# A change to a kernel

A Trainium2 kernel in raw Bass. Each change is traced through the code before it is run; then its result is given, and at the end why.

## The inputs

From the reference program:

~~~python
kernel_name = 'mk_cond_seq_d2_seqx_r8_58cd03'
~~~

The reference program's inputs, by name, type and shape:

~~~text
x: float32 [2, 512, 128]
cond_1024: float32 [2, 128]
L0_cond_ln1_g: float32 [128]
L0_cond_ln1_b: float32 [128]
L0_cond_ln2_g: float32 [128]
L0_cond_ln2_b: float32 [128]
L0_cond_ada_w: float32 [128, 768]
L0_cond_ada_b: float32 [768]
L0_cond_grid_wq: float32 [128, 128]
L0_cond_grid_wk: float32 [128, 128]
L0_cond_grid_wv: float32 [128, 128]
L0_cond_grid_wo: float32 [128, 128]
L0_cond_reg_wq: float32 [128, 128]
L0_cond_reg_wk: float32 [128, 128]
L0_cond_reg_wv: float32 [128, 128]
L0_cond_reg_wo: float32 [128, 128]
L0_cond_ent_wq: float32 [128, 128]
L0_cond_ent_wk: float32 [128, 128]
L0_cond_ent_wv: float32 [128, 128]
L0_cond_ent_wo: float32 [128, 128]
L0_cond_sem_wq: float32 [128, 128]
L0_cond_sem_wk: float32 [128, 128]
L0_cond_sem_wv: float32 [128, 128]
L0_cond_sem_wo: float32 [128, 128]
L0_cond_fus_wg: float32 [512, 4]
L0_cond_fus_bg: float32 [4]
L0_cond_fus_wo: float32 [128, 128]
L0_cond_ffn_w1: float32 [128, 512]
L0_cond_ffn_w2: float32 [512, 128]
L0_cond_ffn_w3: float32 [128, 512]
L1_cond_norm_g: float32 [128]
L1_cond_norm_b: float32 [128]
L1_cond_Wq: float32 [128, 128]
L1_cond_bq: float32 [128]
L1_cond_Wk: float32 [128, 128]
L1_cond_bk: float32 [128]
L1_cond_Wv: float32 [128, 128]
L1_cond_bv: float32 [128]
L1_cond_emb_W: float32 [128, 256]
L1_cond_emb_b: float32 [256]
L1_cond_sn_g: float32 [128]
L1_cond_sn_b: float32 [128]
L1_cond_out_W: float32 [128, 128]
L1_cond_out_b: float32 [128]
~~~

## The kernel

This version passes the check below. Parts that the changes do not touch are left out, as marked.

~~~python
from contextlib import ExitStack
import concourse.bass as bass
from concourse import mybir
F32 = mybir.dt.float32
BF16 = mybir.dt.bfloat16
ALU = mybir.AluOpType
ACT = mybir.ActivationFunctionType
AX = mybir.AxisListType
P = 128
B, S, D = 2, 512, 128
T = B * S
NT = T // P
QT = S // P
H, DH = 16, 8
G = 4
NG = H // G
F = 512
FT = F // P
SCALE = 1.0 / DH ** 0.5
TERMS = 6
DATA = TERMS * DH
MROW = 64
OUTS = 16 * 2 * 3
LOADS = 16 * (2 + 1)
ROWS = MROW + 3 * G
STEPS = 2 * B * NG
VW = 32
WARM = 20
LOOPED = STEPS // 4 - 1
C_GAIN, C_BIAS, C_NG, C_NB, C_BK, C_COND, C_ADA, C_END = 0, 3, 6, 7, 8, 9, 11, 17
A_W, A_GW, A_ID, A_HM, A_LM, A_END = 17, 17 + 768, 17 + 1024, 17 + 1152, 17 + 1280, 17 + 1304
R_G, R_BQ, R_BV, R_OB, R_COND, R_FB, R_END = 0, 256, 384, 512, 640, 896, 900
W_WO, W_FWO, W_FWG, W_W1, W_W3, W_W2, W_QV, W_K, W_OUT, W_END = (
    0, 512, 640, 656, 1168, 1680, 2192, 2448, 2576, 2704)
T_AT = (8, 11, 18, 22)
def program(nc, x, pk_a, pk_b, pk_c, rows, cst_bf, stk_c, stk_o, out):
    ctx = ExitStack()
    with ctx:
        def sb(name, shape, dt=F32):
            return ctx.enter_context(nc.sbuf_tensor(name, shape, dt))
        def sem(name):
            return ctx.enter_context(nc.semaphore(name))
        qk_dram = [[nc.dram_tensor(f"qk_{t}{s}", [B * NG, G, DH, TERMS, S], BF16).ap() for s in "kq"] for t in "gs"]
        x_sb = sb("x_sb", [P, NT, D])
        pa = sb("pa", [P, A_END])
        wb = sb("wb", [P, 1536])
        wc = sb("wc", [P, W_END])
        rw = sb("rw", [P, R_END])
        cb = sb("cb", [P, 2 * P], BF16)
# ... lines 50 to 98 left out
        kx = kvf[:, 8448:9472].rearrange("p (b s) -> p b s", b=B)
        u_sb = a_buf.rearrange("p n g s -> p (n g s)").rearrange("p (f b s) -> p f b s", f=FT, b=B)
        kt_sb = prod[:, 0:1024].rearrange("p (t d) -> p t d", t=NT)
        qT_sb = prod[:, 1024:2048].rearrange("p (b s) -> p b s", b=B)
# ... lines 103 to 114 left out
        OUT_BANKS = ((0, 1, 4), (2, 3, 6), (0, 1, 4), (0, 1, 7))
        OW = D + 4
        LAST = ((0, 1, 7), (2, 3, 4))
        ps = ctx.enter_context(nc.psum_tensor("ps", [P, 8, 512], F32))
        def bank(i):
            return ps[:, i, :]
        names = """warm_in warmed x0_in x1_in pa_in wqk_in wb_in wo_in wc_in rw_in cst_in grid0_out sem0_out grid1_out sem1_out kv_moved out_done
# ... lines 122 to 125 left out
          woT woT_sb fold_mm fold_sb oT oT_sb p_mm logits gate_exp x1_step
          var2 rstd2 xh2_ready xT2 nx2 h_mm h_tanh h_v u_ready y_mm x2_done
          var3 rstd3 xh3_ready xT3 nx3 qv_mm k_mm q_max qv_ready q_exp k_max k_exp kt_mm kt_sb ctx_mm ctx_sb qT qT_sb
          yl_mm var4 rstd4 xh4_ready xT4 h4 h4_tanh u4 z_mm o_ready gb_ready""".split()
        sm = {n: sem(n) for n in names}
# ... lines 131 to 133 left out
        def chainer(eng, s):
            count = [0]
            def link(ins):
                count[0] += 1
                ins.then_inc(s, 1)
                eng.wait_ge(s, count[0])
            return link
# ... lines 141 to 143 left out
        def _(sp):
# ... lines 145 to 154 left out
            sp.dma_start(cb[:, :], cst_bf).then_inc(sm["cst_in"], 16)
            sp.dma_start(wc[:, 0:W_W1], pk_c[:, 0:W_W1]).then_inc(sm["wo_in"], 16)
            sp.dma_start(wc[:, W_W1:W_END], pk_c[:, W_W1:W_END]).then_inc(sm["wc_in"], 16)
            def parts_out(i):
                b, n = i // 4, i % 4
                ty, side = n // 2, n % 2
                dst = qk_dram[ty][side].rearrange("(b g) h d j q -> b (g h d) j q", b=B)[b]
                runs = ((5, 1, 0), (3, 2, 0), (0, 3, 0)) if side else ((0, 3, 0), (3, 2, 1), (5, 1, 2))
                for k, (j0, c, first) in enumerate(runs):
                    sp.wait_ge(sm[f"part{k + 1}"], i + 1)
                    src = parts_mem[:, n, first:first + (c if side else 1), b, :]
                    sp.dma_start(dst[:, j0:j0 + c, :], src if side else src.broadcast_to([P, c, S])) \
                        .then_inc(qk_out[ty][b], 16)
            def load(u, bg):
                for side in range(2):
                    src = qk_dram[u % 2][side].rearrange("n h d j q -> n (d j) h q")
                    sp.dma_start(stk[0:DATA, u, side, :, :], src[bass.ds(bg, 1)].rearrange("o r h q -> (o r) h q")) \
                        .then_inc(load_done[u], 16)
                sp.dma_start(stk[MROW:ROWS, u, 1, :, :].rearrange("r h q -> r (h q)"), stk_o[:, G * S:2 * G * S]) \
                    .then_inc(load_done[u], 16)
            def max_rows(step, u):
                sp.wait_ge(sm["mt_evac"], step + 1)
                sp.dma_start(stk[MROW:ROWS, u, 1, :, :],
                             mrow[:, u % 2, :].unsqueeze(1).broadcast_to([3 * G, G, S])).then_inc(m_done[u], 16)
            def neighbours():
                sp.wait_ge(sm["tok_act"], 3 * NT)
                for slot, to, at, edge, tile_to, tile_at in ((0, 1, 0, 0, 1, 0), (2, 0, 1, P - 1, 0, 1)):
                    far = P - 1 - edge
                    end = (NT - 1) * (edge > 0)
                    for dst, src in ((kv[to:to + P - 1, slot], kv[at:at + P - 1, 1]),
                                     (kv[edge:edge + 1, slot, :, tile_to:tile_to + NT - 1],
                                      kv[far:far + 1, 1, :, tile_at:tile_at + NT - 1]),
                                     (kv[edge:edge + 1, slot, :, end], kv[edge:edge + 1, 1, :, end])):
                        sp.dma_start(dst, src).then_inc(sm["kv_moved"], 16)
# ... lines 189 to 204 left out
            def steps(it, last):
                for u in range(4):
                    n = 4 * it + u
                    if not (last and u == 3):
                        max_rows(n + 1, (u + 1) % 4)
                    if not last:
                        sp.wait_ge(sm["a_free"], 2 + 4 * (n + 1))
                        load(u, 2 * (it + 1) + u // 2)
# ... lines 213 to 221 left out
        def _(gp):
            link = chainer(gp, sm["gp_chain"])
            link(gp.memset(mhalf[:, :], -0.5))
            def inv_std(k, eps, t0, t1, var, ready):
                gp.wait_ge(*var)
                link(gp.tensor_scalar(rstd[:, k, t0:t1], mv[:, k, t0:t1, 1], eps, None, ALU.add))
                gp.tensor_tensor(rstd[:, k, t0:t1], rstd[:, k, t0:t1], mhalf[:, t0:t1], ALU.pow).then_inc(ready, 1)
# ... lines 229 to 235 left out
            def spread_v(u, bg):
                gp.tensor_copy(vb[:, u, :, :, 0:DH].rearrange("p k h (o c) -> p o k h c", o=1),
                               vc[:, u % 2, bass.ds(bg, 1)].rearrange("p o k (h c) -> p o k h c", h=G)).then_inc(v_done[u], 1)
# ... lines 239 to 283 left out
            for b in range(B):
                inv_std(2, 1e-5, QT * b, QT * (b + 1), (sm["var3"], b + 1), sm["rstd3"])
                t = slice(QT * b, QT * (b + 1))
                gp.wait_ge(sm["x2_done"], b + 1)
                gp.tensor_tensor(xgb[:, t, :], x_sb[:, t, :], cgb[:, b:b + 1, :].broadcast_to([P, QT, D]), ALU.add) \
                    .then_inc(sm["gb_ready"], 1)
            for b in range(B):
                inv_std(3, 1e-5, QT * b, QT * (b + 1), (sm["var4"], b + 1), sm["rstd4"])
        def max_evac(act, step, par):
            act.wait_ge(sm["mt_ready"], step + 1)
            act.activation(mrow[:, par, :], bank(7)[0:3 * G, 0:S // 2].bitcast(BF16), ACT.Copy).then_inc(sm["mt_evac"], 1)
        @block.scalar
        def _(act):
# ... lines 297 to 339 left out
            def o_evac(n):
                act.wait_ge(sm["a_free"], 4 * n + 2)
                act.wait_ge(sm["ot_ready"], n + 1)
                act.activation(oev[:, :], bank(6), ACT.Copy).then_inc(sm["o_evac"], 1)
            def steps(it, last):
                for u in range(4):
                    n = 4 * it + u
                    for kt in range(QT):
                        act.wait_ge(sm["a_free"], 4 * n + kt + 1)
                        for p in range(2):
                            act.wait_ge(sm["st_ready"], 8 * n + 2 * kt + p + 1)
                            act.activation(a_buf[:, kt % 2, 2 * p:2 * p + 2, :], ps[:, 2 + 2 * p:4 + 2 * p, :], ACT.Exp) \
                                .then_inc(sm["st_free"], 1)
                            if kt == 0 and p == 1:
                                o_evac(n)
                            if kt == 2 and p == 0 and not (last and u == 3):
                                max_evac(act, n + 1, (u + 1) % 2)
                        if last and u == 0 and kt == 1:
                            act.wait_ge(sm["loc_soft"], 1)
                            act.activation(ls[:, :], ls[:, :], ACT.Exp).then_inc(sm["loc_exp"], 1)
            def gate_exp(k):
                act.wait_ge(sm["logits"], k + 1)
                act.activation(gate[:, k], gate[:, k], ACT.Exp).then_inc(sm["gate_exp"], 1)
# ... lines 363 to 369 left out
            def nx2(b):
                act.wait_ge(sm["xT2"], b + 1)
                act.activation(nT[:, b, :], bank((5, 0)[b]), ACT.Identity, scale=ga[:, 1, b:b + 1],
                               bias=ba[:, 1, b:b + 1]).then_inc(sm["nx2"], 1)
            def h_tanh(b, f):
                n = FT * b + f
                act.wait_ge(sm["h_mm"], n + 1)
                if n >= 2:
                    act.wait_ge(sm["h_v"], n - 1)
                act.activation(th[:, n % 2], bank(2 + 2 * (n % 2)), ACT.Tanh, scale=0.5).then_inc(sm["h_tanh"], 1)
            def nx3(b):
                act.wait_ge(sm["xT3"], b + 1)
                act.activation(nT[:, b, :], bank(LAST[b][0]), ACT.Identity, scale=pa[:, C_NG:C_NG + 1],
                               bias=pa[:, C_NB:C_NB + 1]).then_inc(sm["nx3"], 1)
            def k_exp(b):
                act.wait_ge(sm["k_max"], b + 1)
                act.activation(kx[:, b, :], bank(LAST[b][2]), ACT.Exp, bias=ksm[:, b, 2:3],
                               accum_out=ksm[:, b, 3:4]).then_inc(sm["k_exp"], 1)
            def q_exp(b):
                act.wait_ge(sm["q_max"], b + 1)
                qb = q_sb[:, QT * b:QT * (b + 1), :]
                act.activation(qb, qb, ACT.Exp).then_inc(sm["q_exp"], 1)
            def k_copy(b):
                act.wait_ge(sm["kt_mm"], b + 1)
                act.activation(kt_sb[:, QT * b:QT * (b + 1), :], bank(LAST[b][2]).rearrange("p (t d) -> p t d", t=QT),
                               ACT.Copy).then_inc(sm["kt_sb"], 1)
            def q_copy(b):
                act.wait_ge(sm["qT"], b + 1)
                act.activation(qT_sb[:, b, :], bank(LAST[b][0]), ACT.Copy).then_inc(sm["qT_sb"], 1)
            def h4(b):
                act.wait_ge(sm["xT4"], b + 1)
                act.activation(hT[:, b, :], bank(LAST[b][0]), ACT.Identity, scale=ga[:, 2, b:b + 1],
                               bias=ba[:, 2, b:b + 1]).then_inc(sm["h4"], 1)
                act.wait_ge(sm["h4"], b + 1)
                act.activation(t4[:, b, :], hT[:, b, :], ACT.Tanh, scale=0.5).then_inc(sm["h4_tanh"], 1)
            def o_copy(t):
                act.wait_ge(sm["oT"], t + 1)
                act.activation(oT_sb[:, t % QT], bank(5 + t % 2 * 2).rearrange("p (i c) -> p i c", i=4), ACT.Copy) \
                    .then_inc(sm["oT_sb"], 1)
# ... lines 409 to 439 left out
        def _(dve):
            link = chainer(dve, sm["dve_chain"])
            def stats(k, t, src):
                link(dve.bn_stats(bst[:, t, :], src))
                return dve.bn_aggr(mv[:, k, t, :], bst[:, t, :])
            def normalise(k, t, dst, src):
                return dve.tensor_scalar(dst, src, mv[:, k, t, 0:1], rstd[:, k, t:t + 1], ALU.subtract, ALU.mult)
# ... lines 447 to 493 left out
            def row_max(step, r, par):
                dve.wait_ge(sm["s_ready"], 16 * step + r + 1)
                dve.tensor_reduce(mneg[:, par, r:r + 1], bank(r % 2), AX.X, ALU.max, negate=True) \
                    .then_inc(sm["s_max"], 1)
# ... lines 498 to 514 left out
            def o_inv(n):
                t7 = bank(7).rearrange("p (n c) -> p n c", c=VW)
                dve.wait_ge(sm["ot_ready"], n + 2)
                dve.reciprocal(orec[:, :].unsqueeze(2), t7[:, :, DH:DH + 1]).then_inc(sm["o_rec"], 1)
            def o_norm(n, ty, slot):
                t4d = bank(7).rearrange("p (q h c) -> p q h c", q=QT, c=VW)
                dve.wait_ge(sm["o_rec"], n + 1)
                dst = o_sb[:, ty, :, bass.ds(slot, 1), :].rearrange("p q o (h d) -> p q (o h) d", d=DH)
                inv = orec[:, :].rearrange("p (q h) -> p q h", q=QT).unsqueeze(3).broadcast_to([P, QT, G, DH])
                dve.tensor_tensor(dst, t4d[:, :, :, 0:DH], inv, ALU.mult).then_inc(sm["o_norm"], 1)
            def fold():
                dve.wait_ge(sm["fold_mm"], 1)
                for i, n, bk in ((0, 3, 6), (3, 1, 7)):
                    src = bank(bk)[:, 0:n * (D + 4)].rearrange("p (i c) -> p i c", i=n)
                    for b in range(B):
                        dve.tensor_tensor(wop[:, b, i:i + n, 0:D], src[:, :, 0:D],
                                          gr[:, b:b + 1, 0:D].broadcast_to([P, n, D]), ALU.mult)
                    ins = dve.tensor_copy(wop[:, :, i:i + n, D:D + 4],
                                          src[:, :, D:D + 4].unsqueeze(1).broadcast_to([P, B, n, 4]))
                ins.then_inc(sm["fold_sb"], 1)
                dve.wait_ge(sm["fold_sb"], 1)
                dve.memset(bank(6), 1.0).then_inc(sm["primed"], 1)
            for step in range(2):
                for r in range(4 * G):
                    row_max(step, r, step)
                    if step == 1 and r < 5:
                        split(0, 0, r)
                    if step == 0 and r == 8:
                        fold()
            def steps(it, last):
                for u in range(4):
                    n = 4 * it + u
                    ahead = not (last and u >= 2)
                    for kt in range(QT):
                        for r in range(4 * kt, 4 * kt + 4):
                            if ahead:
                                row_max(n + 2, r, u % 2)
                            if r < 5 and not (last and u == 3):
                                split(n + 1, (u + 1) % 2, r)
                            if r == 4:
                                o_inv(n)
                            if r == 5:
                                o_norm(n, (u + 1) % 2, 2 * it + (u + 1) // 2)
                            if last and 16 * (u - 2) + r in T_AT:
                                t = T_AT.index(16 * (u - 2) + r)
                                dve.wait_ge(sm["oT"], t + 1)
                                dve.tensor_copy(oT_sb[:, t], bank(t % 2).rearrange("p (i c) -> p i c", i=4)) \
                                    .then_inc(sm["oT_sb"], 1)
                            if last and (u, r) in ((0, 11), (0, 15), (1, 3), (1, 7)):
                                c = NT * H // 4 * (2 * u + (r % 8 == 7 or r == 15))
                                dve.wait_ge(sm["loc_sum"], 1)
                                dve.reciprocal(lsm[:, :, c:c + NT * H // 4], lsm[:, :, c:c + NT * H // 4]) \
                                    .then_inc(sm["loc_inv"], 1)
            def gate_logits(k):
                g, g3 = gate[:, k], gate_3[:, k]
                b0, _, b3 = OUT_BANKS[k]
                dve.wait_ge(sm["p_mm"], 2 * (k + 1))
                first3 = ps[:, b0:b0 + 2, 0:3 * OW].rearrange("p j (i c) -> p j c i", i=3)
                fourth = bank(b3)[:, 0:2 * OW].rearrange("p (j c) -> p j c", j=2)
                dve.tensor_reduce(g, first3[:, :, D:OW, :], AX.X, ALU.add)
                link(dve.tensor_tensor(g3, fourth[:, :, D:OW], rw[:, R_FB:R_FB + 4].unsqueeze(1).broadcast_to([P, 2, 4]),
                                       ALU.add))
                link(dve.tensor_tensor(g, g, g3, ALU.add))
                link(dve.tensor_reduce(gate_r[:, k, 0], g, AX.X, ALU.max))
                dve.tensor_tensor(g, g, gate_r[:, k, 0].unsqueeze(2).broadcast_to([P, 2, 4]), ALU.subtract) \
                    .then_inc(sm["logits"], 1)
            def x1_pair(k):
                g = gate[:, k]
                dve.wait_ge(sm["gate_exp"], k + 1)
                link(dve.tensor_reduce(gate_r[:, k, 1], g, AX.X, ALU.add))
                link(dve.reciprocal(gate_r[:, k, 1], gate_r[:, k, 1]))
                link(dve.tensor_tensor(g, g, gate_r[:, k, 1].unsqueeze(2).broadcast_to([P, 2, 4]), ALU.mult))
                for m in range(8):
                    j, i = m % 2, m // 2
                    t = 2 * k + j
                    if m >= 2:
                        dve.wait_ge(sm["x1_step"], 8 * k + m - 1)
                    src = bank(OUT_BANKS[k][j])[:, OW * i:OW * i + D] if i < 3 else \
                        bank(OUT_BANKS[k][2])[:, OW * j:OW * j + D]
                    dve.scalar_tensor_tensor(x_sb[:, t, :], src, g[:, j, i:i + 1], x_sb[:, t, :], ALU.mult, ALU.add) \
                        .then_inc(sm["x1_step"], 1)
            def norm_stats(k, b, src, ready, done=0):
                for t in range(done, QT):
                    ins = dve.bn_stats(bst[:, QT * b + t, :], src[:, t, :])
                link(ins)
                for t in range(QT):
                    ins = dve.bn_aggr(mv[:, k, QT * b + t, :], bst[:, QT * b + t, :])
                ins.then_inc(ready, 1)
            def xhat(k, b, src, var, inv, ready):
                dve.wait_ge(inv, b + 1)
                dve.wait_ge(var, b + 1)
                for t in range(QT):
                    normalise(k, QT * b + t, xh[:, QT * b + t, :], src[:, t, :]).then_inc(ready, 1)
            def tiles(b):
                return x_sb[:, QT * b:QT * (b + 1), :]
            def early_stats2(b):
                dve.wait_ge(sm["x1_step"], 16 * b + 8)
                for t in range(2):
                    dve.bn_stats(bst[:, QT * b + t, :], tiles(b)[:, t, :])
            def stats2(b):
                dve.wait_ge(sm["x1_step"], 16 * (b + 1))
                norm_stats(1, b, tiles(b), sm["var2"], done=2)
            def xh2(b):
                xhat(1, b, tiles(b), sm["var2"], sm["rstd2"], sm["xh2_ready"])
            with dve.Fori(0, LOOPED) as it:
                steps(it, False)
            l5 = ls[:, :].rearrange("p (n c) -> p n c", n=5)
            dve.wait_ge(sm["loc_scores"], 1)
            link(dve.tensor_tensor(lsm[:, :, :], l5[:, 0:4:3, :], l5[:, 1:5:3, :], ALU.max))
            dve.tensor_tensor(lsm[:, 0, :], lsm[:, 0, :], l5[:, 2, :], ALU.max).then_inc(sm["loc_max"], 1)
            steps(LOOPED, True)
            def ffn(b, f):
                n = FT * b + f
                dve.wait_ge(sm["h_tanh"], n + 1)
                dve.scalar_tensor_tensor(hv[:, n % 2], th[:, n % 2], 1.0, bank(2 + 2 * (n % 2)), ALU.add, ALU.mult) \
                    .then_inc(sm["h_v"], 1)
                dve.wait_ge(sm["h_v"], n + 1)
                dve.tensor_tensor(u_sb[:, f, b, :], hv[:, n % 2], bank(3 + 2 * (n % 2)), ALU.mult).then_inc(sm["u_ready"], 1)
            def x2(b):
                dve.wait_ge(sm["y_mm"], b + 1)
                hb = xh[:, QT * b:QT * (b + 1), :]
                link(dve.tensor_tensor(hb, bank(6).rearrange("p (t d) -> p t d", t=QT),
                                       gr[:, b:b + 1, D:2 * D].broadcast_to([P, QT, D]), ALU.mult))
                dve.tensor_tensor(tiles(b), tiles(b), hb, ALU.add).then_inc(sm["x2_done"], 1)
                dve.wait_ge(sm["x2_done"], b + 1)
                norm_stats(2, b, tiles(b), sm["var3"])
            def xh3(b):
                xhat(2, b, tiles(b), sm["var3"], sm["rstd3"], sm["xh3_ready"])
            def k_max(b):
                k = ksm[:, b, :]
                dve.wait_ge(sm["k_mm"], b + 1)
                link(dve.tensor_reduce(k[:, 0:1], bank(LAST[b][2]), AX.X, ALU.max))
                link(dve.tensor_tensor(k[:, 1:2], k[:, 0:1], pa[:, C_BK:C_BK + 1], ALU.add))
                dve.tensor_tensor(k[:, 2:3], pa[:, C_BK:C_BK + 1], k[:, 1:2], ALU.subtract).then_inc(sm["k_max"], 1)
            def heads(b):
                return q_sb[:, QT * b:QT * (b + 1), :].rearrange("p t (h d) -> p (t h) d", d=DH)
            def q_max(b):
                dve.wait_ge(sm["qv_mm"], b + 1)
                x0 = LAST[b][0]
                qv = ps[:, x0:x0 + 2, :].rearrange("p n (t c) -> p (n t) c", t=2)
                link(dve.tensor_tensor(q_sb[:, QT * b:QT * (b + 1), :], qv[:, :, 0:D],
                                       rw[:, R_BQ:R_BQ + P].unsqueeze(1).broadcast_to([P, QT, D]), ALU.add))
                link(dve.tensor_reduce(qmx[:, b, :], heads(b), AX.X, ALU.max))
                dve.tensor_tensor(heads(b), heads(b), qmx[:, b, :].unsqueeze(2).broadcast_to([P, QT * H, DH]), ALU.subtract) \
                    .then_inc(sm["q_max"], 1)
                dve.tensor_tensor(v_sb[:, QT * b:QT * (b + 1), :], qv[:, :, D:2 * D],
                                  rw[:, R_BV:R_BV + P].unsqueeze(1).broadcast_to([P, QT, D]), ALU.add) \
                    .then_inc(sm["qv_ready"], 1)
            def q_sums(b):
                dve.wait_ge(sm["q_exp"], b + 1)
                link(dve.tensor_reduce(qsm[:, b, :], heads(b), AX.X, ALU.add))
                link(dve.reciprocal(qsm[:, b, :], qsm[:, b, :]))
            def context(b):
                dve.wait_ge(sm["k_exp"], b + 1)
                link(dve.reciprocal(ksm[:, b, 4:5], ksm[:, b, 3:4]))
                dve.wait_ge(sm["ctx_mm"], b + 1)
                dve.scalar_tensor_tensor(ctx_sb[:, b, :], bank(LAST[b][1])[:, 0:D], ksm[:, b, 4:5], hmask, ALU.mult, ALU.mult) \
                    .then_inc(sm["ctx_sb"], 1)
            def stats4(b):
                dve.wait_ge(sm["yl_mm"], b + 1)
                yb = xh[:, QT * b:QT * (b + 1), :]
                link(dve.tensor_tensor(yb.rearrange("p t (h d) -> p (t h) d", d=DH),
                                       bank(LAST[b][2]).rearrange("p (g d) -> p g d", d=DH),
                                       qsm[:, b, :].unsqueeze(2).broadcast_to([P, QT * H, DH]), ALU.mult))
                norm_stats(3, b, yb, sm["var4"])
            def xh4(b):
                xhat(3, b, xh[:, QT * b:QT * (b + 1), :], sm["var4"], sm["rstd4"], sm["xh4_ready"])
            def silu4(b):
                dve.wait_ge(sm["h4_tanh"], b + 1)
                dve.scalar_tensor_tensor(t4[:, b, :], t4[:, b, :], 1.0, hT[:, b, :], ALU.add, ALU.mult) \
                    .then_inc(sm["u4"], 1)
            def result(b):
                dve.wait_ge(sm["z_mm"], b + 1)
                dve.wait_ge(sm["gb_ready"], b + 1)
                hb = xh[:, QT * b:QT * (b + 1), :]
                link(dve.tensor_tensor(hb, bank(LAST[b][1]).rearrange("p (t d) -> p t d", t=QT),
                                       cgh[:, b:b + 1, :].broadcast_to([P, QT, D]), ALU.mult))
                dve.tensor_tensor(tiles(b), hb, xgb[:, QT * b:QT * (b + 1), :], ALU.add).then_inc(sm["o_ready"], 1)
            gate_logits(0)
            o_inv(STEPS)
            o_norm(STEPS, 1, B * NG)
            x1_pair(0)
            gate_logits(1)
            early_stats2(0)
            x1_pair(1)
            stats2(0)
            gate_logits(2)
            xh2(0)
            x1_pair(2)
            early_stats2(1)
            ffn(0, 0)
            gate_logits(3)
            x1_pair(3)
            ffn(0, 1)
            ffn(0, 2)
            stats2(1)
            ffn(0, 3)
            xh2(1)
            x2(0)
            ffn(1, 0)
            ffn(1, 1)
            xh3(0)
            ffn(1, 2)
            k_max(0)
            q_max(0)
            ffn(1, 3)
            q_sums(0)
            x2(1)
            context(0)
            xh3(1)
            stats4(0)
            k_max(1)
            xh4(0)
            q_max(1)
            silu4(0)
            q_sums(1)
            result(0)
            context(1)
            stats4(1)
            xh4(1)
            silu4(1)
            result(1)
        def ffn_out(pe, b, at):
            pe.wait_ge(sm["u_ready"], FT * (b + 1))
            if b > 0:
                pe.wait_ge(sm["x2_done"], b)
            for t in at:
                for f in range(FT):
                    ins = pe.matmul(bank(6)[:, P * t:P * (t + 1)], u_sb[:, f, b, P * t:P * (t + 1)],
                                    wc[:, W_W2 + P * f:W_W2 + P * (f + 1)], start=f == 0, stop=f == FT - 1)
            if at[-1] == QT - 1:
                ins.then_inc(sm["y_mm"], 1)
        @block.tensor
        def _(pe):
            pe.sem_inc(sm["ot_ready"], 1)
            pe.sem_inc(sm["a_free"], 2)
            pe.wait_ge(sm["warm_in"], 1)
            for _ in range(WARM):
                ins = pe.matmul(bank(0), parts_mem[:, 0, 0, 0, 0:P], parts_mem[:, 0, 0, 0, :], start=True, stop=True)
            ins.then_inc(sm["warmed"], 1)
            pe.wait_ge(sm["pa_in"], 16)
            pe.wait_ge(sm["silb_ready"], 1)
            for j in range(6):
                ins = pe.matmul(bank(2)[:, 2 * j:2 * j + 2], pa[:, A_W + P * j:A_W + P * (j + 1)], sil[:, 2, :],
                                start=True, stop=True)
            ins.then_inc(sm["ada_mm"], 1)
            def transposes(bk, src, dst, ready, base):
                for t in range(QT):
                    pe.wait_ge(ready, base + t + 1)
                    ins = pe.transpose(bank(bk)[:, P * t:P * (t + 1)], src[:, base + t, :], ident)
                ins.then_inc(dst, 1)
            for b in range(B):
                transposes(b, xh1, sm["xT1"], sm["xh1_ready"], QT * b)
            for b in range(B):
                ins = pe.matmul(bank(3)[:, 256 * b:256 * (b + 1)], silb[:, b, :], pa[:, A_GW:A_GW + 256],
                                start=True, stop=True)
            ins.then_inc(sm["gr_mm"], 1)
            def qk_product(i):
                b, n = i // 4, i % 4
                pe.wait_ge(sm["nx_ready"], b + 1)
                if i >= 4:
                    pe.wait_ge(sm["resid1"], i - 3)
                pe.matmul(bank(4 + n), wb[:, P * n:P * (n + 1)], nxb[:, b, :], start=True, stop=True).then_inc(sm["qk_mm"], 1)
            def token_product(j, halves=(0, 1)):
                dst = bank(2 + j % 4)
                if halves[0] == 0:
                    if j == 0:
                        pe.wait_ge(sm["ga_ready"], 1)
                    elif j == 1:
                        pe.wait_ge(sm["gr_ready"], 1)
                    elif j < 4:
                        pe.wait_ge(sm["resid1"], 3 + j)
                    else:
                        done = j - 3
                        pe.wait_ge(sm["tok_act"], 2 * min(done, NT) + max(done - NT, 0))
                b, q = j % NT // QT, j % QT
                side, c = (nxb, 512 * (1 + j // NT)) if j < 2 * NT else (nxs, 1280)
                for half in halves:
                    ins = pe.matmul(dst[:, 256 * half:256 * (half + 1)], side[:, b, P * q:P * (q + 1)],
                                    wb[:, c + 256 * half:c + 256 * (half + 1)], start=True, stop=True)
                if halves[-1] == 1 or j >= 2 * NT:
                    ins.then_inc(sm["tok_mm"], 1)
            def token_unit(k):
                if k < 24:
                    token_product(4 + k // 2, (k % 2,))
                else:
                    token_product(k - 8, (0,))
            pe.wait_ge(sm["wqk_in"], 16)
            for i in range(6):
                qk_product(i)
            pe.wait_ge(sm["wb_in"], 16)
            for j in range(2):
                token_product(j)
                qk_product(6 + j)
            for j in range(2, 4):
                token_product(j)
            def wo_transposes():
                pe.wait_ge(sm["wo_in"], 16)
                for i in range(4):
                    ins = pe.transpose(bank(7)[:, P * i:P * (i + 1)], wc[:, W_WO + P * i:W_WO + P * (i + 1)], ident)
                ins.then_inc(sm["woT"], 1)
            def fold():
                pe.wait_ge(sm["woT_sb"], 1)
                for i in range(4):
                    dst = bank(6 + i // 3)[:, (D + 4) * (i % 3):(D + 4) * (i % 3 + 1)]
                    pe.matmul(dst[:, 0:D], woT_sb[:, i, :], wc[:, W_FWO:W_FWO + D], start=True, stop=True)
                    ins = pe.matmul(dst[:, D:D + 4], woT_sb[:, i, :], wc[:, W_FWG + 4 * i:W_FWG + 4 * (i + 1)],
                                    start=True, stop=True)
                ins.then_inc(sm["fold_mm"], 1)
            def score(u, r, step):
                h, q = r // QT, r % QT
                dst = bank(r % 2)
                if step is not None:
                    pe.wait_ge(sm["s_max"], 16 * step + r - 1)
                ins = pe.matmul(dst, stk[:, u, 1, h, P * q:P * (q + 1)], stk[:, u, 0, h, :], start=True, stop=u % 2 == 1)
                if u % 2 == 0:
                    ins = pe.matmul(dst[:, P * q:P * (q + 1)], ident_b, diag_b, start=False, stop=True)
                ins.then_inc(sm["s_ready"], 1)
            def score_t(u, kt, h, step):
                if h % 2 == 0:
                    pe.wait_ge(sm["st_free"], 8 * step + 2 * kt + h // 2 + 1)
                dst = bank(2 + h)
                ins = pe.matmul(dst, stk[:, u, 0, h, P * kt:P * (kt + 1)], stk[:, u, 1, h, :], start=True, stop=u % 2 == 1)
                if u % 2 == 0:
                    ins = pe.matmul(dst[:, P * kt:P * (kt + 1)], ident_b, diag_b, start=False, stop=True)
                if h % 2 == 1:
                    ins.then_inc(sm["st_ready"], 1)
            def weighted(u, kt, step, half):
                if half == 0:
                    pe.wait_ge(sm["st_free"], 2 + 8 * step + 2 * kt + 2)
                    if kt == 0:
                        pe.wait_ge(sm["o_evac"], step + 1)
                q = slice(S // 2 * half, S // 2 * (half + 1))
                for h in range(G):
                    ins = pe.matmul(bank(6)[VW * h:VW * (h + 1), q], vb[:, u, kt, h, :],
                                    a_buf[:, kt % 2, h, q], start=kt == 0 and half == 0, stop=kt == QT - 1 and half == 1)
                if half == 1:
                    ins.then_inc(sm["a_free"], 1)
            def o_back(n):
                pe.wait_ge(sm["mt_evac"], n + 1)
                pe.wait_ge(sm["o_evac"], n + 1)
                for q in range(QT):
                    ins = pe.transpose(bank(7)[:, P * q:P * (q + 1)], oev[:, P * q:P * (q + 1)], ident)
                ins.then_inc(sm["ot_ready"], 1)
            def max_t(step, par, normed):
                pe.wait_ge(sm["m_split"], step + 1)
                if normed is not None:
                    pe.wait_ge(sm["o_norm"], normed)
                for q in range(QT):
                    ins = pe.transpose(bank(7)[0:3 * G, P // 2 * q:P // 2 * (q + 1)].bitcast(BF16),
                                       mprt[:, par, q].rearrange("p c h -> p (c h)"), ident_b)
                ins.then_inc(sm["mt_ready"], 1)
            pe.wait_ge(sm["cst_in"], 48)
            pe.wait_ge(sm["nxs_ready"], 2)
            pe.wait_ge(sm["gr_ready"], 1)
            for step in range(2):
                pe.wait_ge(load_done[step], LOADS)
                for r in range(4 * G):
                    score(step, r, step if 16 * step + r >= 2 else None)
                    token_unit(16 * step + r)
                    if step == 0 and r == 3:
                        wo_transposes()
                    if step == 0 and r == 7:
                        fold()
                    if step == 1 and r == 8:
                        pe.wait_ge(sm["fold_sb"], 1)
                        max_t(0, 0, None)
            pe.wait_ge(m_done[0], 16)
            pe.wait_ge(sm["tok_act"], 4 * NT)
            for h in range(G):
                score_t(0, 0, h, 0)
            def out_t(t):
                b, q = t // QT, t % QT
                if t == 0:
                    pe.wait_ge(sm["loc_out"], 1)
                    pe.wait_ge(sm["s_max"], 16 * STEPS)
                elif t == QT:
                    pe.wait_ge(sm["o_norm"], STEPS + 1)
                elif t not in (1, QT + 1):
                    pe.wait_ge(sm["oT_sb"], t - 1)
                def tile(ty):
                    first = b * NG + 1
                    return o_sb[:, ty, q, first:first + NG, :].rearrange("p g c -> p (g c)")
                srcs = [tile(0), o_loc[:, 0, t, :], o_loc[:, 1, t, :], tile(1)]
                for i, src in enumerate(srcs):
                    ins = pe.transpose(bank((t % 2, 5 + t % 2 * 2)[b])[:, P * i:P * (i + 1)], src, ident)
                ins.then_inc(sm["oT"], 1)
            def steps(it, last):
                for u in range(4):
                    n = 4 * it + u
                    ahead = not (last and u >= 2)
                    w = (u + 2) % 4
                    for kt in range(QT):
                        if kt == 0 and ahead:
                            pe.wait_ge(load_done[w], LOADS * (it + 1 + (u >= 2)))
                        more = not (last and u == 3 and kt == 3)
                        if kt == 3 and more:
                            pe.wait_ge(m_done[(u + 1) % 4], 16 * (it + 1 + (u == 3)))
                        def st(h):
                            if more and kt < 3:
                                score_t(u, kt + 1, h, n)
                            elif more:
                                score_t((u + 1) % 4, 0, h, n + 1)
                        def s(i):
                            if ahead:
                                score(w, 4 * kt + i, n + 2)
                            elif 16 * (u - 2) + 4 * kt + i in T_AT:
                                out_t(T_AT.index(16 * (u - 2) + 4 * kt + i))
                        s(0)
                        st(0)
                        st(1)
                        s(1)
                        if kt == 0:
                            pe.wait_ge(v_done[u], it + 1)
                        weighted(u, kt, n, 0)
                        if kt == 1 and not (last and u == 3):
                            max_t(n + 1, (u + 1) % 2, n + 1)
                        s(2)
                        st(2)
                        st(3)
                        s(3)
                        weighted(u, kt, n, 1)
                        if kt == 0:
                            o_back(n)
            with pe.Fori(0, LOOPED) as it:
                steps(it, False)
            steps(LOOPED, True)
            def out_product(t):
                k, j = t // 2, t % 2
                pe.wait_ge(sm["oT_sb"], (QT, QT, NT, NT)[k])
                if k == 1:
                    pe.wait_ge(sm["o_evac"], STEPS + 1)
                elif k >= 2:
                    pe.wait_ge(sm["x1_step"], 8 if k == 2 else 24)
                for i in range(4):
                    bk, c = (OUT_BANKS[k][j], OW * i) if i < 3 else (OUT_BANKS[k][2], OW * j)
                    ins = pe.matmul(bank(bk)[:, c:c + OW], oT_sb[:, t % QT, i, :], wop[:, t // QT, i, :],
                                    start=True, stop=True)
                ins.then_inc(sm["p_mm"], 1)
            def h_products(b, f):
                n = FT * b + f
                pe.wait_ge(sm["nx2"], b + 1)
                if n >= 2:
                    pe.wait_ge(sm["u_ready"], n - 1)
                for k, w in enumerate((W_W1, W_W3)):
                    ins = pe.matmul(bank(2 + 2 * (n % 2) + k), wc[:, w + P * f:w + P * (f + 1)], nT[:, b, :],
                                    start=True, stop=True)
                ins.then_inc(sm["h_mm"], 1)
            def kqv(b):
                x0, x1, x2 = LAST[b]
                pe.wait_ge(sm["nx3"], b + 1)
                pe.wait_ge(sm["nx2"], B)
                pe.matmul(bank(x2), wc[:, W_K:W_K + D], nT[:, b, :], start=True, stop=True).then_inc(sm["k_mm"], 1)
                for t in range(QT):
                    ins = pe.matmul(ps[:, x0 + t // 2, 256 * (t % 2):256 * (t % 2 + 1)], nT[:, b, P * t:P * (t + 1)],
                                    wc[:, W_QV:W_QV + 256], start=True, stop=True)
                ins.then_inc(sm["qv_mm"], 1)
            def k_back(b):
                pe.wait_ge(sm["k_exp"], b + 1)
                for t in range(QT):
                    ins = pe.transpose(bank(LAST[b][2])[:, P * t:P * (t + 1)], kx[:, b, P * t:P * (t + 1)], ident)
                ins.then_inc(sm["kt_mm"], 1)
            def q_back(b):
                pe.wait_ge(sm["q_exp"], b + 1)
                pe.wait_ge(sm["qv_ready"], b + 1)
                for t in range(QT):
                    ins = pe.transpose(bank(LAST[b][0])[:, P * t:P * (t + 1)], q_sb[:, QT * b + t, :], ident)
                ins.then_inc(sm["qT"], 1)
            def context(b):
                pe.wait_ge(sm["kt_sb"], b + 1)
                pe.wait_ge(sm["qv_ready"], b + 1)
                for t in range(QT):
                    ins = pe.matmul(bank(LAST[b][1])[:, 0:D], kt_sb[:, QT * b + t, :], v_sb[:, QT * b + t, :],
                                    start=t == 0, stop=t == QT - 1)
                ins.then_inc(sm["ctx_mm"], 1)
            def linear_out(b):
                pe.wait_ge(sm["ctx_sb"], b + 1)
                pe.wait_ge(sm["qT_sb"], b + 1)
                for t in range(QT):
                    ins = pe.matmul(bank(LAST[b][2])[:, P * t:P * (t + 1)], qT_sb[:, b, P * t:P * (t + 1)], ctx_sb[:, b, :],
                                    start=True, stop=True)
                ins.then_inc(sm["yl_mm"], 1)
            def last_product(b):
                pe.wait_ge(sm["u4"], b + 1)
                for t in range(QT):
                    ins = pe.matmul(bank(LAST[b][1])[:, P * t:P * (t + 1)], t4[:, b, P * t:P * (t + 1)],
                                    wc[:, W_OUT:W_OUT + D], start=True, stop=True)
                ins.then_inc(sm["z_mm"], 1)
            def xT2(b):
                pe.wait_ge(sm["oT_sb"], NT)
                transposes((5, 0)[b], xh, sm["xT2"], sm["xh2_ready"], QT * b)
            def xT3(b):
                transposes(LAST[b][0], xh, sm["xT3"], sm["xh3_ready"], QT * b)
            def xT4(b):
                transposes(LAST[b][0], xh, sm["xT4"], sm["xh4_ready"], QT * b)
            def keep_warm(bk, n):
                for _ in range(n):
                    pe.matmul(bank(bk)[:, 0:2 * P], ident_b, cb[:, :], start=True, stop=True)
            pe.wait_ge(sm["wc_in"], 16)
            for t in range(2):
                out_product(t)
            pe.wait_ge(sm["o_norm"], STEPS)
            pe.wait_ge(sm["o_evac"], STEPS + 1)
            for q in range(QT):
                ins = pe.transpose(bank(7)[:, P * q:P * (q + 1)], oev[:, P * q:P * (q + 1)], ident)
            ins.then_inc(sm["ot_ready"], 1)
            for t in range(2, QT):
                out_product(t)
            for t in range(QT, NT):
                out_t(t)
            pe.wait_ge(sm["oT_sb"], NT)
            keep_warm(5, 8)
            out_product(4)
            out_product(5)
            keep_warm(5, 30)
            xT2(0)
            keep_warm(7, 10)
            h_products(0, 0)
            out_product(6)
            out_product(7)
            h_products(0, 1)
            h_products(0, 2)
            h_products(0, 3)
            keep_warm(6, 12)
            ffn_out(pe, 0, (0, 1))
            xT2(1)
            ffn_out(pe, 0, (2, 3))
            h_products(1, 0)
            h_products(1, 1)
            keep_warm(7, 18)
            xT3(0)
            h_products(1, 2)
            kqv(0)
            h_products(1, 3)
            k_back(0)
            pe.wait_ge(sm["x2_done"], 1)
            keep_warm(6, 24)
            ffn_out(pe, 1, range(QT))
            q_back(0)
            keep_warm(5, 16)
            context(0)
            linear_out(0)
            keep_warm(5, 8)
            xT3(1)
            keep_warm(5, 8)
            kqv(1)
            xT4(0)
            keep_warm(5, 16)
            k_back(1)
            q_back(1)
            keep_warm(5, 8)
            last_product(0)
            context(1)
            keep_warm(5, 8)
            linear_out(1)
            keep_warm(5, 32)
            xT4(1)
            keep_warm(5, 18)
            last_product(1)
def _constants():
    import numpy as np
    bf = mybir.dt.np(BF16)
    tok = np.arange(S)
    tile, at = tok // P, tok % P
    kside = np.zeros((MROW - DATA, S), np.float32)
    qside = np.zeros((MROW - DATA, S), np.float32)
    for t in range(QT):
        s = np.sign(tile - t).astype(np.float32)
        kside[3 * t] = -s * P * (tile - t)
        kside[3 * t + 1] = -s * at
        kside[3 * t + 2] = s
        qside[3 * t] = tile == t
        qside[3 * t + 1] = tile == t
        qside[3 * t + 2] = (tile == t) * at
    stk_c = np.zeros((MROW - DATA, 4, 2, G, S), np.float32)
    for u in (0, 2):
        stk_c[:, u, 0] = kside[:, None, :]
        stk_c[:, u, 1] = qside[:, None, :]
    stk_o = np.zeros((3, G, 4, 2, G, S), np.float32)
    for h in range(G):
        stk_o[:, h, :, 0, h] = 1.0
    i = np.arange(P)
    diag = -np.abs(i[:, None] - i[None, :]).astype(np.float32)
    cst_bf = np.concatenate([np.eye(P, dtype=np.float32), diag], 1)
    hmask = (i[:, None] // DH == i[None, :] // DH).astype(np.float32)
    lmask = np.zeros((P, 3, NT), np.float32)
    for t in range(NT):
        if t % QT == 0:
            lmask[0, 0, t] = -1e9
        if t % QT == QT - 1:
            lmask[P - 1, 2, t] = -1e9
    return (np.eye(P, dtype=np.float32), hmask, lmask.reshape(P, 3 * NT), cst_bf.astype(bf),
            stk_c.reshape(MROW - DATA, -1).astype(bf), stk_o.reshape(3 * G, -1).astype(bf))
def kernel(**inputs):
    import numpy as np
    import concourse.bacc as bacc
    from concourse.bass_utils import run_bass_kernel_spmd as run
    a = {k: np.asarray(v) for k, v in inputs.items()}
    l0 = {k[8:]: v for k, v in a.items() if k.startswith("L0_cond_")}
    l1 = {k[8:]: v for k, v in a.items() if k.startswith("L1_cond_")}
    eye, hmask, lmask, cst_bf, stk_c, stk_o = _constants()
    def block(w, j):
        return w[..., P * j:P * (j + 1)]
    aw, ab, ew, eb = l0["ada_w"], l0["ada_b"], l1["emb_W"], l1["emb_b"]
    cond = a["cond_1024"]
    cols = np.stack([l0["ln1_g"], l0["ln2_g"], l1["sn_g"], l0["ln1_b"], l0["ln2_b"], l1["sn_b"], l1["norm_g"], l1["norm_b"],
                     l1["bk"], cond[0], cond[1], block(ab, 1), block(ab, 4), block(eb, 0), block(ab, 0), block(ab, 3),
                     block(eb, 1)], 1)
    pk_a = np.concatenate([cols, block(aw, 1), block(aw, 4), block(ew, 0), block(aw, 0), block(aw, 3), block(ew, 1),
                           block(aw, 2), block(aw, 5), eye, hmask, lmask], 1)
    pk_b = np.concatenate([l0["grid_wk"], l0["grid_wq"], l0["sem_wk"], l0["sem_wq"],
                           l0["reg_wq"], l0["ent_wq"], l0["grid_wv"], l0["sem_wv"],
                           l0["reg_wk"], l0["reg_wv"], l0["ent_wk"], l0["ent_wv"]], 1)
    fwg = l0["fus_wg"].reshape(4, P, 4).transpose(1, 0, 2).reshape(P, 16)
    w2 = l0["ffn_w2"].reshape(FT, P, D).transpose(1, 0, 2).reshape(P, FT * D)
    pk_c = np.concatenate([l0["grid_wo"], l0["reg_wo"], l0["ent_wo"], l0["sem_wo"], l0["fus_wo"], fwg,
                           l0["ffn_w1"], l0["ffn_w3"], w2, l1["Wq"], l1["Wv"], l1["Wk"], l1["out_W"]], 1)
    row = np.concatenate([block(ab, 2), block(ab, 5), l1["bq"], l1["bv"], l1["out_b"], cond[0], cond[1], l0["fus_bg"]])
    arrays = {"x": a["x"], "pk_a": pk_a, "pk_b": pk_b, "pk_c": pk_c, "rows": np.broadcast_to(row, (P, R_END)),
              "cst_bf": cst_bf, "stk_c": stk_c, "stk_o": stk_o}
    arrays = {k: np.ascontiguousarray(v) for k, v in arrays.items()}
    nc = bacc.Bacc("TRN2", target_bir_lowering=False, num_devices=1)
    args = [nc.dram_tensor(k, v.shape, mybir.dt.from_np(v.dtype), kind="ExternalInput").ap() for k, v in arrays.items()]
    args.append(nc.dram_tensor("out", (B, S, D), F32, kind="ExternalOutput").ap())
    program(nc, *args)
    r = run(nc, [arrays], core_ids=[0])
    return r.results[0]["out"]
~~~

## The check

Each version is built for the chip and then run in the instruction-level simulator with its race detector on. The run must end, and the outputs must be finite and agree with the reference within bounds. A version can fail by a data race, a semaphore race, a deadlock, NaN or inf, wrong values, a read of memory that it has not written, or a refusal by the build. The simulator fills memory that was never written with NaN and refuses most reads of bytes that still belong to an earlier tile.

## Change 1, to the kernel above

~~~diff
--- before.py
+++ after.py
@@ -734,16 +734,6 @@
             xh4(1)
             silu4(1)
             result(1)
-        def ffn_out(pe, b, at):
-            pe.wait_ge(sm["u_ready"], FT * (b + 1))
-            if b > 0:
-                pe.wait_ge(sm["x2_done"], b)
-            for t in at:
-                for f in range(FT):
-                    ins = pe.matmul(bank(6)[:, P * t:P * (t + 1)], u_sb[:, f, b, P * t:P * (t + 1)],
-                                    wc[:, W_W2 + P * f:W_W2 + P * (f + 1)], start=f == 0, stop=f == FT - 1)
-            if at[-1] == QT - 1:
-                ins.then_inc(sm["y_mm"], 1)
         @block.tensor
         def _(pe):
             pe.sem_inc(sm["ot_ready"], 1)
@@ -960,6 +950,16 @@
                     ins = pe.matmul(bank(2 + 2 * (n % 2) + k), wc[:, w + P * f:w + P * (f + 1)], nT[:, b, :],
                                     start=True, stop=True)
                 ins.then_inc(sm["h_mm"], 1)
+            def ffn_out(b, f):
+                pe.wait_ge(sm["u_ready"], FT * b + f + 1)
+                if b > 0 and f == 0:
+                    pe.wait_ge(sm["x2_done"], b)
+                for t in range(QT):
+                    ins = pe.matmul(bank(6)[:, P * t:P * (t + 1)], u_sb[:, f, b, P * t:P * (t + 1)],
+                                    wc[:, W_W2 + P * f:W_W2 + P * (f + 1)], start=f == 0 and t == 0,
+                                    stop=f == FT - 1 and t == QT - 1)
+                if f == FT - 1:
+                    ins.then_inc(sm["y_mm"], 1)
             def kqv(b):
                 x0, x1, x2 = LAST[b]
                 pe.wait_ge(sm["nx3"], b + 1)
@@ -1034,23 +1034,27 @@
             out_product(7)
             h_products(0, 1)
             h_products(0, 2)
+            ffn_out(0, 0)
             h_products(0, 3)
-            keep_warm(6, 12)
-            ffn_out(pe, 0, (0, 1))
+            ffn_out(0, 1)
+            ffn_out(0, 2)
+            keep_warm(7, 8)
+            ffn_out(0, 3)
             xT2(1)
-            ffn_out(pe, 0, (2, 3))
+            keep_warm(7, 8)
             h_products(1, 0)
             h_products(1, 1)
-            keep_warm(7, 18)
+            keep_warm(7, 4)
+            ffn_out(1, 0)
             xT3(0)
             h_products(1, 2)
+            ffn_out(1, 1)
             kqv(0)
             h_products(1, 3)
+            ffn_out(1, 2)
             k_back(0)
-            pe.wait_ge(sm["x2_done"], 1)
-            keep_warm(6, 24)
-            ffn_out(pe, 1, range(QT))
             q_back(0)
+            ffn_out(1, 3)
             keep_warm(5, 16)
             context(0)
             linear_out(0)
~~~

### Trace

1. Hunks in order.
 - Hunk 1 removes `ffn_out(pe, b, at)`, including its waits on `u_ready` (all four tiles of a batch) and on `x2_done`.
 - Hunk 2 adds `ffn_out(b, f)` as a closure of `_(pe)`. It makes four matmuls into bank 6 for one f, waits `u_ready` at `FT * b + f + 1`, waits `x2_done` at b for b > 0 and f == 0, and sets start only at f == 0, t == 0 and stop only at f == 3, t == 3.
 - Hunk 3 spreads the calls among the h products, moves dummy matmuls from bank 6 to bank 7, drops `pe.wait_ge(sm["x2_done"], 1)` and `keep_warm(6, 24)`, and puts `q_back(0)` ahead of the last `ffn_out`.

2. Does one start flag for the whole bank still give right sums? For b = 0, f = 0, t = 0, the matmul writes columns 0..127 on 128 partitions with start. The Trainium skill's PSUM page says such a matmul clears the bits of the whole 2 KiB bank over the quadrants written, here all four. Then t = 1, 2, 3 at columns 128, 256, 384 run without start, find clear bits and overwrite, setting them. At f = 1..3 the bits are set and every tile adds. Each column range receives four products, f in order 0..3, as before. The flag thus avoids stale sums from `out_product` or the memset of bank 6.

3. Does anything restart or write bank 6 between f = 0 and f = 3? For b = 0 the calls between are `h_products(0, 3)` (n = 3, banks 4 and 5) and `keep_warm(7, 8)` (bank 7). For b = 1 they are `xT3(0)` (bank 0), `h_products(1, 2)` (banks 2, 3), `kqv(0)` (banks 0, 1, 7), `h_products(1, 3)` (banks 4, 5), `k_back(0)` (bank 7) and `q_back(0)` (bank 0). None touches bank 6, so the open group keeps its bits.

4. Could the missing stop flags on columns 0..383 matter? The PSUM page gives the last flag no observable effect. `weighted` also stops only at `kt == QT-1 and half == 1`, leaving its first half's columns without a stop, and `o_evac` reads them. The values are not affected.

5. Is bank 6 free before `ffn_out(0, 0)`? `OUT_BANKS[1]` is (2, 3, 6), so `gate_logits(1)` and `x1_pair(1)` read it. The PE has passed `out_product(6)`, which waits `x1_step` at 24; x1_pair(1) ends at 16. The readers are finished.

6. Are the bytes of `u_sb` written before each read? The DVE increments `u_ready` once per `ffn(b, f)`, in order (0,0)..(0,3), (1,0)..(1,3). `ffn_out(0, 0)` waits 1, `ffn_out(0, 3)` waits 4, `ffn_out(1, 0)` waits 5, `ffn_out(1, 3)` waits 8. Each value is exactly the one posted by the instruction that writes `u_sb[:, f, b, :]`. All increments come from one engine, so no other increment can meet the wait.

7. Does `keep_warm(7, 8)` hit a live bank 7? `out_product(6)` and `out_product(7)` put the fourth part in bank 7, and `gate_logits(3)` and `x1_pair(3)` read it. DVE order is `ffn(0, 0)`, `gate_logits(3)`, `x1_pair(3)`, `ffn(0, 1)`. The dummies follow `ffn_out(0, 2)`, which waits `u_ready` 3, later than x1_pair(3) on that in-order queue; moreover `ffn(0, 1)` consumes no earlier than it. The engine page makes VectorE strict FIFO, and a completed later instruction there follows the reads. The two later dummies, 8 and 4, precede `kqv(0)`, and nobody reads bank 7 in between.

8. Does the first half of the sequence still progress?
 - `ffn_out(0, 1)` needs DVE `ffn(0, 1)`, behind `x1_pair(3)`, whose `p_mm` 8 is already issued.
 - `ffn_out(0, 2)` needs `h_mm` 3, issued before.
 - `ffn_out(0, 3)` needs `h_mm` 4, from `h_products(0, 3)`, issued before, and `stats2(1)`, which needs `x1_step` 32.
 - The old code also waited `u_ready` 4 ahead of `xT2(1)`.
 - `xT2(1)` needs `xh2(1)`, which the DVE issues after `ffn(0, 3)` and before `x2(0)`.
 These close without a cycle.

9. Batch 1: `ffn_out(1, 0)` waits `u_ready` 5 and `x2_done` 1. `x2(0)` needs `y_mm` 1, posted by `ffn_out(0, 3)`. `ffn(1, 0)` needs `h_mm` 5, from `h_products(1, 0)`, which waits `nx2` 2 after `xT2(1)`. All of that precedes on the PE queue. The removed `x2_done` wait guarded the removed dummies in bank 6 and the old group; its duty is now done at f == 0, before the first write, so the DVE read of bank 6 in `x2(0)` is over.

10. `ffn_out(1, 1)` waits 6, with `h_mm` 6 issued earlier. `ffn_out(1, 2)` waits 7: `h_products(1, 2)` is earlier, and DVE `xh3(0)` before `ffn(1, 2)` needs `var3` of batch 0 only. The scalar queue's order is left out. A constraint remains: DVE `ffn(1, 2)` precedes `k_max(0)`, so the tanh of (1, 2) cannot sit behind `k_exp(0)` or anything after `k_back(0)` without stalling the old version too. That wait can be met.

11. Could `q_back(0)` before `ffn_out(1, 3)` close a cycle? `q_back(0)` waits `q_exp` 1 and `qv_ready` 1. Those come from `q_max(0)`, on the DVE before `ffn(1, 3)`, and from the scalar engine. Would an activation ahead of `q_exp(0)` need `y_mm` 2? On the DVE, `q_sums(0)`, needing `q_exp(0)`, stands before `x2(1)`, needing `y_mm` 2, so nothing derived from x2(1) can be ahead of `q_exp(0)`. Tanh (1, 3) has `h_mm` 8 already. Progress holds. Then `ffn_out(1, 3)` posts `y_mm` 2.

12. Does the earlier `q_back(0)` expose a memory clash? Bank 0 held q and v; the DVE reads it until `qv_ready`, which is waited on. `q_copy(0)` then writes `qT_sb = prod[:, 1024:2048]`, possibly while `ffn(1, 3)` runs; the homes of `hv`, `th` and `q_sb` are in lines left out, so an overlap with `prod` cannot be judged. Printed `u_sb` lies in `a_buf`, apart from `prod`.

13. `keep_warm(5, 16)` writes bank 5, which `ffn(1, 3)` reads as `bank(3 + 2 * (n % 2))`. It follows `ffn_out(1, 3)`, whose `u_ready` 8 is posted by that very read.

14. What of `xh`? `x2(0)` overwrites tiles 0..3 after `y_mm` 1, and `xT2(0)` was earlier on PE. `x2(1)` overwrites tiles 4..7 after `y_mm` 2, behind `xT2(1)`. Operands are the same shapes and memories, and the old three-argument call appears nowhere in the new sequence.

15. Weighing: no fault is found. The riskiest new accesses are the t = 1..3 writes without start, closed by the whole-bank clear at `start=f == 0 and t == 0`, and the batch 1 restart of bank 6, closed by `pe.wait_ge(sm["x2_done"], b)`. The remaining doubt is the unseen aliasing around `prod`. The forecast is that the version will pass.

Verdict before the run: it passes the check (chance of passing: 88 in 100).

### Result

The version passed the check.

## Why change 1 passed

A near version failed with a data race:

~~~text
PsumBankConflict: PSUM bank conflict (core 0): DVE READ(ps) and the earlier PE WRITE(ps) both use PSUM bank 5, partitions 0-31, and nothing orders them: the earlier instruction is PE instruction #1713 and engine DVE is only synchronized with PE instructions through #1697.
Prior Instruction I-3599 :  PE Matmult out=[dt.float32@ps_set+2560:[[4096, 128], [1, 256]]] in=[dt.bfloat16@cb_set:[[256, 128], [1, 256]], dt.bfloat16@cb_set:[[256, 128], [1, 128]]] start_tensor_calc=True stop_tensor_calc=True tile_size=(128, 128) tile_position=(0, 0) 
[cut]
~~~

From that version to this one:

~~~diff
--- before.py
+++ after.py
@@ -1054,7 +1054,6 @@
             ffn_out(1, 2)
             k_back(0)
-            keep_warm(5, 8)
+            q_back(0)
             ffn_out(1, 3)
-            q_back(0)
             keep_warm(5, 16)
             context(0)
~~~

The easiest break is bank 5. `h_products(1, 3)` (n = 7) writes banks 4 and 5, and DVE `ffn(1, 3)` reads bank 5 through `bank(3 + 2 * (n % 2))`. The next dummies in that bank are `keep_warm(5, 16)`. They are safe because they follow `ffn_out(1, 3)`: its `pe.wait_ge(sm["u_ready"], FT * b + f + 1)` is 8, the increment posted by the instruction that reads bank 5.

The near version has `keep_warm(5, 8)` between `k_back(0)` and `ffn_out(1, 3)`, ahead of that wait. The message names a PE write at ps offset 2560 (5 × 512, bank 5), 256 columns wide, from `cb`: the `keep_warm` shape. DVE is synchronized only through PE #1697, likely the end of `h_products(1, 3)`; four matmuls of `ffn_out(1, 2)`, four transposes of `k_back(0)` and eight dummies reach #1713.

The deciding rule is the message's: two engines on one bank and partitions need an order. The PSUM page agrees, and calls it a hardware error.

The regrouped sums hold too: by the PSUM page the single start clears the whole bank's bits, so tiles 1 to 3 first overwrite and then add, and no call between writes bank 6. What a chip does with this version is not run.

The trace in hindsight. The forecast was right. Step 13 decided it: it put `keep_warm(5, 16)` behind `ffn_out(1, 3)` and its `u_ready` value 8, the order the near version lacks. Steps 2 and 3 soundly close the single start flag.

Step 10 is false in "needs `var3` of batch 0 only": `xhat` waits `inv`, here `rstd3` at 1, as well as `var3`; progress is unaffected.

Steps 10 and 11 touch a scalar order that is left out; step 11 closes its part through the DVE order `q_sums(0)` before `x2(1)`. Step 12 left open the homes of `hv`, `th` and `q_sb`; the pass settles that doubt for the simulator only. Step 15 ranked the start flag and the bank 6 restart above bank 5, where the near version failed.

To carry over. When dummy matmuls or split accumulation groups are moved along the PE queue, check for each dummy's PSUM bank that a PE wait already passed covers the last read or write of that bank by each other engine (it may be met by that instruction or by a later compute instruction on that engine's queue, not by a trailing nop), and that no start falls inside an open group of that bank.
